# A change to a kernel

A Trainium2 kernel in Tile for eight cores. Each change is traced through the code before it is run; then its result is given, and at the end why.

## The inputs

From the reference program:

~~~python
kernel_name = 'mk_decoder_preln_d1_seqx_r8_2707fd'
~~~

The reference program's inputs, by name, type and shape, before any split over the cores:

~~~text
x: bfloat16 [16, 128, 256]
fside_S2_0: bfloat16 [128]
ctx_2048: bfloat16 [16, 128, 256]
L0_attn_W_Q: bfloat16 [16, 256, 128]
L0_attn_b_Q: bfloat16 [16, 128]
L0_attn_W_K: bfloat16 [16, 256, 128]
L0_attn_b_K: bfloat16 [16, 128]
L0_attn_W_V: bfloat16 [16, 256, 128]
L0_attn_b_V: bfloat16 [16, 128]
L0_attn_W_O: bfloat16 [16, 128, 256]
L0_attn_b_O: bfloat16 [256]
L0_xattn_k: bfloat16 [16, 256]
L0_ffn_gate_w: bfloat16 [16, 256]
L0_ffn_expert_gate_up: bfloat16 [16, 352, 256]
L0_ffn_expert_down: bfloat16 [16, 256, 176]
L0_ffn_shared_gate_up: bfloat16 [1408, 256]
L0_ffn_shared_down: bfloat16 [256, 704]
L0_ffn_shared_gate_vec: bfloat16 [1, 256]
~~~

## The kernel

This version passes the check below.

~~~python
from contextlib import ExitStack
import ml_dtypes
import numpy as np
import concourse.bass as bass
from concourse import mybir
BF = mybir.dt.bfloat16
F32 = mybir.dt.float32
ACT = mybir.ActivationFunctionType
ALU = mybir.AluOpType
AX = mybir.AxisListType
BFN = ml_dtypes.bfloat16
AXES = ("core_a", "core_b", "hbm")
EPS = 1e-5
GROUP = [list(range(8))]
def input_shard_spec():
    return {
        "x": (AXES, None, None),
        "ctx_2048": (AXES, None, None),
        "L0_ffn_expert_gate_up": (AXES, None, None),
        "L0_ffn_shared_gate_up": (AXES, None),
    }
def _tables():
    f = np.arange(64)
    inv = 1.0 / 10000.0 ** (2 * f / 128.0)
    ang = np.outer(inv, np.arange(128))
    s0 = 128.0 ** -0.25
    cos, sin = np.tile(np.cos(ang) * s0, (2, 2)), np.tile(np.sin(ang) * s0, (2, 2))
    rope = np.concatenate([cos, sin, -sin, cos], 1)
    ident = np.eye(128)
    q = np.arange(128) % 64
    mask_a = np.where(np.arange(64)[None, :] <= q[:, None], 0.0, -1e30)
    mask_b = np.where(np.arange(128)[None, :] <= 64 + q[:, None], 0.0, -1e30)
    bd = np.kron(np.eye(16), np.ones((8, 8)))
    z = np.zeros((128, 184))
    for b in range(2):
        for j in range(8):
            z[b * 64 + j * 8:b * 64 + j * 8 + 8, 56 + b * 64 + j] = 1.0
    const = np.concatenate([ident, mask_a, mask_b, bd, z, rope], 1)
    ex = np.kron(np.eye(16), np.ones((1, 8)))
    return const.astype(BFN), ex.astype(BFN)
def kernel(tc, ins, outs):
    nc = tc.nc
    out = outs[0]
    x, ctxi, fside = ins["x"], ins["ctx_2048"], ins["fside_S2_0"]
    WQ, WK, WV, WO = (ins["L0_attn_W_" + s] for s in "QKVO")
    bQ, bK, bV, bO = (ins["L0_attn_b_" + s] for s in "QKVO")
    kx = ins["L0_xattn_k"]
    gw, egu, edn = ins["L0_ffn_gate_w"], ins["L0_ffn_expert_gate_up"], ins["L0_ffn_expert_down"]
    sgu, sdn, svec = ins["L0_ffn_shared_gate_up"], ins["L0_ffn_shared_down"], ins["L0_ffn_shared_gate_vec"]
    const_np, ex_np = _tables()
    const_d = nc.inline_tensor(const_np, name="const_tab")
    exp_d = nc.inline_tensor(ex_np, name="exp_tab")
    kpad_d = nc.dram_tensor("kpad_d", [16, 384], BF)
    sy, pe, ve, sc, gp = nc.sync, nc.tensor, nc.vector, nc.scalar, nc.gpsimd
    with ExitStack() as es:
        P1 = es.enter_context(tc.tile_pool(name="p1", bufs=1))
        W = es.enter_context(tc.tile_pool(name="work", bufs=2))
        PS = es.enter_context(tc.tile_pool(name="ps", bufs=2, space=bass.MemoryType.PSUM))
        xnat = P1.tile([128, 2, 256], BF, name="xnat")
        sy.dma_start(out=xnat[:], in_=x[:, :, :].rearrange("b q c -> q b c"))
        NC = const_np.shape[1]
        const = P1.tile([128, 632], BF, name="const")
        sc.dma_start(out=const[:], in_=const_d[:, 0:632])
        ident = const[:, 0:128]
        mask_a = const[:, 128:192]
        mask_b = const[:, 192:320]
        bd = const[:, 320:448]
        zsel = const[:, 448:632]
        brow2 = P1.tile([8, 2, 256], BF, name="brow2")
        for i, bsrc in enumerate((bQ, bK)):
            sc.dma_start(out=brow2[:, i, :], in_=bsrc[:, :].rearrange("(a b) d -> a (b d)", b=2))
        kf = P1.tile([16, 256], BF, name="kf")
        sc.dma_start(out=kf[:], in_=kx[:, :])
        ropet = P1.tile([128, 1024], BF, name="ropet")
        sc.dma_start(out=ropet[:], in_=const_d[:, 632:1656])
        rope = ropet[:].rearrange("p (e c t) -> p e c t", e=2, c=2)
        kz = P1.tile([16, 384], BF, name="kz")
        gp.memset(kz[:], 0.0)
        gp.tensor_copy(out=kz[:, 0:256], in_=kf[:, 255::-1])
        gp.dma_start(out=kpad_d[:, :], in_=kz[:])
        wqk = [P1.tile([128, 2, 2, 4, 128], BF, name=f"wqk{g}", tag=f"wqk{g}") for g in range(4)]
        wq, wk = [w[:, 0] for w in wqk], [w[:, 1] for w in wqk]
        wv = [P1.tile([128, 4, 2, 128], BF, name=f"wv{g}") for g in range(4)]
        w1r = P1.tile([88, 8, 256], BF, name="w1r", tag="w1r")
        s1r = P1.tile([88, 2, 256], BF, name="s1r")
        def ldqk(dst, src, g):
            for k in range(2):
                sy.dma_start(out=dst[g][:, k],
                             in_=src[g * 4:(g + 1) * 4].rearrange("n (p k) d -> k p n d", k=2)[k])
        def ldv(g):
            sy.dma_start(out=wv[g][:].rearrange("p n k d -> p n (k d)"),
                         in_=WV[g * 4:(g + 1) * 4].rearrange("n (p k) d -> p n (k d)", k=2))
        for h in range(2):
            for g in (2 * h, 2 * h + 1):
                ldqk(wq, WQ, g)
                ldqk(wk, WK, g)
            if h == 0:
                brow = P1.tile([16, 128], BF, name="brow")
                sy.dma_start(out=brow[:], in_=bV[:, :])
            if h == 1:
                sy.dma_start(out=w1r[:], in_=egu[:, :, :].rearrange("e r c -> (e r) c").rearrange("(a p) c -> p a c", p=88))
                sy.dma_start(out=s1r[:], in_=sgu[:, :].rearrange("(a p) c -> p a c", p=88))
            ldv(2 * h)
            ldv(2 * h + 1)
        cx = P1.tile([128, 2, 256], BF, name="cx")
        xres = P1.tile([128, 2, 256], BF, name="xres")
        for dst, src in ((cx, ctxi), (xres, x)):
            for b in range(2):
                sy.dma_start(out=dst[b * 64:(b + 1) * 64], in_=src[b].rearrange("(t q) c -> q t c", t=2))
        fs = P1.tile([128, 2], BF, name="fs")
        for b in range(2):
            sy.dma_start(out=fs[b * 64:(b + 1) * 64, :], in_=fside[:].rearrange("(t q) -> q t", t=2))
        wo = P1.tile([128, 16, 256], BF, name="wo")
        for h in range(2):
            sy.dma_start(out=wo[:, h * 8:(h + 1) * 8], in_=WO[h * 8:(h + 1) * 8].rearrange("n d m -> d n m"))
        bo_r = P1.tile([1, 256], BF, name="bo_r")
        sy.dma_start(out=bo_r[:], in_=bO[:].unsqueeze(0))
        tt = P1.tile([128, 16, 256], BF, name="tt")
        kb = kpad_d[:, :]
        x1r = P1.tile([128, 16, 256], BF, name="x1r")
        for h in range(2):
            sy.dma_start(out=tt[:, h * 8:(h + 1) * 8],
                         in_=bass.AP(tensor=kb.tensor, offset=kb.offset + h * 8 * 384, ap=[[1, 128], [384, 8], [1, 256]]))
        for b in range(2):
            for j in range(8):
                p0 = b * 64 + j * 8
                sy.dma_start(out=x1r[p0:p0 + 8, :, :], in_=ctxi[b].rearrange("(h i) l -> i h l", i=8))
        gr = P1.tile([17, 256], BF, name="gr")
        sy.dma_start(out=gr[0:16, :], in_=gw[:, :])
        sy.dma_start(out=gr[16:17, :], in_=svec[:, :])
        expm = P1.tile([16, 128], BF, name="expm")
        sy.dma_start(out=expm[:], in_=exp_d[:, :])
        w2r = [P1.tile([128, 16, 176], BF, name=f"w2r{hb}", tag=f"wqk{hb}") for hb in range(2)]
        for hb in range(2):
            sy.dma_start(out=w2r[hb][:], in_=edn[:, hb * 128:(hb + 1) * 128, :].rearrange("e p i -> p e i"))
        s2r = P1.tile([128, 2, 704], BF, name="s2r")
        sy.dma_start(out=s2r[:], in_=sdn[:, :].rearrange("(h p) i -> p h i", p=128))
        ones = P1.tile([1, 256], BF, name="ones")
        ve.memset(ones[:], 1.0)
        mhalf = P1.tile([128, 1], F32, name="mhalf")
        gp.memset(mhalf[:], -0.5)
        def layernorm(src, dst):
            st = W.tile([128, 6], F32, tag="lnst", name="lnst")
            mv = W.tile([128, 2], F32, tag="lnmv", name="lnmv")
            ve.bn_stats(out=st[:], in_=src)
            ve.bn_aggr(out=mv[:], in_=st[:])
            r2 = W.tile([128, 1], F32, tag="lnr2", name="lnr2")
            ve.tensor_scalar(out=mv[:, 1:2], in0=mv[:, 1:2], scalar1=EPS, scalar2=None, op0=ALU.add)
            gp.tensor_tensor(out=r2[:], in0=mv[:, 1:2], in1=mhalf[:], op=ALU.pow)
            ve.tensor_scalar(out=dst, in0=src, scalar1=mv[:, 0:1], scalar2=r2[:, 0:1],
                             op0=ALU.subtract, op1=ALU.mult)
        def mtile(shape, tag="m", dt=F32, bufs=None):
            return PS.tile(shape, dt, tag=tag, name="ps_" + tag, **({"bufs": bufs} if bufs else {}))
        bsb = P1.tile([128, 2, 2, 8], F32, name="bsb")
        ptb = mtile([128, 32], "tp", BF)
        for i in range(2):
            for eo in range(2):
                pe.transpose(ptb[:, (i * 2 + eo) * 8:(i * 2 + eo + 1) * 8], brow2[:, i, eo::2], ident[0:8, 0:8])
        ve.tensor_copy(out=bsb[:].rearrange("p a b c -> p (a b c)"), in_=ptb[:])
        xnT = P1.tile([128, 2, 2, 128], BF, name="xnT")
        for b in range(2):
            xn = W.tile([128, 256], BF, tag="xn")
            layernorm(xnat[:, b, :], xn[:])
            pt = mtile([128, 2, 128], "tp", BF)
            for k in range(2):
                pe.transpose(pt[:, k, :], xn[:, k::2], ident)
            ve.tensor_copy(out=xnT[:, :, b, :], in_=pt[:])
        qkr = P1.tile([128, 2, 8, 2, 256], BF, name="qkr")
        qr, kr = qkr[:, 0], qkr[:, 1]
        def proj_qk(pr):
            g, o = pr // 2, (pr % 2) * 2
            for i, wt in enumerate((wq, wk)):
                pq = mtile([128, 2, 256], "acc" if i else "m")
                for eo in range(2):
                    for k in range(2):
                        lw = wt[g][:, k].rearrange("p n d -> p (n d)")[:, o * 128 + eo:(o + 2) * 128:2]
                        pe.matmul(pq[:, eo, :], lhsT=lw, rhs=xnT[:, k].rearrange("p b q -> p (b q)"),
                                  start=(k == 0), stop=(k == 1))
                eo_s = W.tile([128, 2, 256], BF, tag="eo", bufs=3, name="eo")
                for eo in range(2):
                    sc.activation(out=eo_s[:, eo, :], in_=pq[:, eo, :], func=ACT.Identity,
                                  bias=bsb[:, i, eo, pr:pr + 1], scale=1.0)
                ab = W.tile([128, 2, 2, 256], BF, tag="ab", bufs=3, name="ab")
                ve.tensor_tensor(out=ab[:], in0=eo_s[:].unsqueeze(2).to_broadcast([128, 2, 2, 256]), in1=rope,
                                 op=ALU.mult)
                abf = ab[:].rearrange("p e c t -> p e (c t)")
                eng = gp if i == 1 else ve
                eng.tensor_tensor(out=qkr[:, i, pr].rearrange("p c t -> p (c t)"), in0=abf[:, 0], in1=abf[:, 1],
                                  op=ALU.add)
        vs = P1.tile([128, 2, 16, 128], BF, name="vs")
        def proj_v(g):
            for b in range(2):
                pv = mtile([128, 512], "acc" if b else "m")
                for k in range(2):
                    pe.matmul(pv[:], lhsT=xnT[:, k, b, :], rhs=wv[g][:, :, k, :], start=(k == 0), stop=(k == 1))
                (ve.tensor_copy if b else sc.copy)(out=vs[:, b, g * 4:(g + 1) * 4, :], in_=pv[:].rearrange("p (n d) -> p n d", n=4))
        mine_e = P1.tile([128, 4, 352], BF, name="mine_e")
        mine_s = P1.tile([128, 2, 176], BF, name="mine_s")
        w1e = P1.tile([128, 4, 8, 352], BF, name="w1e")
        w1s = P1.tile([128, 2, 1472], BF, name="w1s")
        def shard_w1():
            ve.memset(w1s[:, :, 1408:1472], 0.0)
            for k in range(2):
                pt = mtile([128, 880], "tp", BF)
                for e in range(2):
                    for gu in range(2):
                        for h in range(2):
                            c0 = gu * 352 + e * 176 + h * 88
                            pe.transpose(pt[:, c0:c0 + 88], w1r[:, e * 4 + gu * 2 + h, k * 128:(k + 1) * 128],
                                         ident[0:88, 0:88])
                for h in range(2):
                    pe.transpose(pt[:, 704 + h * 88:792 + h * 88], s1r[:, h, k * 128:(k + 1) * 128],
                                 ident[0:88, 0:88])
                ve.tensor_copy(out=mine_e[:, 2 * k:2 * k + 2, :], in_=pt[:, 0:704].rearrange("p (g f) -> p g f", g=2))
                ve.tensor_copy(out=mine_s[:, k, :], in_=pt[:, 704:880])
            w1s_v = w1s[:, :, 0:1408].rearrange("p k (r f) -> p k r f", r=8)
            with tc.collective(replica_groups=GROUP, shared_outs=[w1e[:], w1s[:]], sems=2) as cc:
                r0, r1 = cc.sems
                i0 = cc.remote_dma_broadcast_einops(w1e[:], mine_e[:], remote_sem=r0, repeat="R p a f -> S p a R f")
                i1 = cc.remote_dma_broadcast_einops(w1s_v, mine_s[:], remote_sem=r1, repeat="R p a f -> S p a R f")
                cc.wait_inc(r0, i0, acquire=[w1e[:]])
                cc.wait_inc(r1, i1, acquire=[w1s[:]])
        zT = P1.tile([128, 2, 16, 128], BF, name="zT")
        def attn_group(t, par, prs):
            nh = len(prs)
            L = 64 * (t + 1)
            ps = mtile([128, nh, L], "s")
            mask = mask_a if t == 0 else mask_b
            pe.matmul(ps[:], lhsT=ident, rhs=mask.unsqueeze(1).to_broadcast([128, nh, L]), start=True, stop=False,
                      skip_group_check=True)
            sl = slice(par * 64, par * 64 + 64)
            for u, pr in enumerate(prs):
                for b in range(2):
                    for c in range(2):
                        q0 = b * 128 + t * 64
                        pe.matmul(ps[b * 64:(b + 1) * 64, u, :], lhsT=qr[sl, pr, c, q0:q0 + 64],
                                  rhs=kr[sl, pr, c, b * 128:b * 128 + L], start=False, stop=(c == 1),
                                  skip_group_check=True)
            nm = W.tile([128, 4], F32, tag="nm", name="nm")
            ve.tensor_reduce(out=nm[:], in_=ps[:], axis=AX.X, op=ALU.max, negate=True)
            p_s = W.tile([128, nh, L], BF, tag="p_s", name="p_s", bufs=2)
            rsum = W.tile([128, 4], F32, tag="rsum", name="rsum")
            for u in range(nh):
                sc.activation(out=p_s[:, u, :], in_=ps[:, u, :], func=ACT.Exp, bias=nm[:, u:u + 1], scale=1.0,
                              accum_out=rsum[:, u:u + 1])
            rinv = W.tile([128, 4], F32, tag="rinv", name="rinv")
            ve.reciprocal(out=rinv[:], in_=rsum[:])
            pn = W.tile([128, nh, L], BF, tag="pn", name="pn")
            gp.tensor_tensor(out=pn[:], in0=p_s[:], in1=rinv[:].unsqueeze(2).to_broadcast([128, nh, L]), op=ALU.mult)
            yield
            ptp = mtile([L, nh, 128], "tp", BF)
            for u in range(nh):
                pe.transpose(ptp[:, u, :], pn[:, u, :], ident)
            pT = W.tile([128, 4, 128], BF, tag="pT", name="pT")
            ve.tensor_copy(out=pT[0:L], in_=ptp[:])
            pz = mtile([128, 4, 128], "m")
            for u in range(4):
                n = prs[u] * 2 + par
                for b in range(2):
                    bs = slice(b * 64, (b + 1) * 64)
                    pe.matmul(pz[:, u, bs], lhsT=vs[0:L, b, n, :], rhs=pT[0:L, u, bs], start=True, stop=True)
            n0 = prs[0] * 2 + par
            sc.copy(out=zT[:, t, n0:n0 + 7:2, :], in_=pz[:])
            yield
        skx = P1.tile([128, 2, 256], BF, name="skx")
        x2T = P1.tile([128, 2, 2, 128], BF, name="x2T")
        x2e = P1.tile([128, 2, 2, 128, 8], BF, name="x2e")
        def ctx_ops(t):
            if True:
                gp.tensor_scalar(out=skx[:, t, :], in0=cx[:, t, :], scalar1=fs[:, t:t + 1], scalar2=None, op0=ALU.mult)
                pt = mtile([128, 2, 128], "tp", BF)
                for mb in range(2):
                    pe.transpose(pt[:, mb, :], cx[:, t, mb * 128:(mb + 1) * 128], ident)
                for mb in range(2):
                    ve.tensor_copy(out=x2T[:, t, mb, :].rearrange("p (h b j) -> p b h j", h=8, b=2),
                                   in_=pt[:, mb].rearrange("p (b h j) -> p b h j", b=2, h=8))
                    gp.tensor_copy(out=x2e[:, t, mb], in_=x2T[:, t, mb, :].unsqueeze(2).to_broadcast([128, 128, 8]))
        bor = P1.tile([1, 256], BF, name="bor")
        bvT = P1.tile([128, 16], BF, name="bvT")
        def bor_ops():
            ptv = mtile([128, 16], "tp", BF)
            pe.transpose(ptv[:], brow[:], ident[0:16, 0:16])
            ve.tensor_copy(out=bvT[:], in_=ptv[:])
            pb = mtile([1, 256], "acc")
            for n in range(16):
                pe.matmul(pb[:], lhsT=bvT[:, n:n + 1], rhs=wo[:, n, :], start=(n == 0), stop=False)
            pe.matmul(pb[:], lhsT=ones[:, 0:1], rhs=bo_r[:], start=False, stop=True)
            ve.tensor_copy(out=bor[:], in_=pb[:])
        h1 = P1.tile([128, 2, 256], F32, name="h1")
        h2 = P1.tile([128, 2, 256], F32, name="h2")
        x3T = P1.tile([128, 2, 2, 128], BF, name="x3T")
        kv = P1.tile([128, 2, 16, 8, 8], BF, name="kv", tag="w1r")
        wmix = P1.tile([128, 2, 4, 128], BF, name="wmix")
        gT = P1.tile([128, 2, 17], BF, name="gT")
        vecb = P1.tile([128, 2, 128], BF, name="vecb")
        def gate_ops():
            pt = mtile([128, 2, 18], "tp", BF)
            for k in range(2):
                pe.transpose(pt[:, k, 0:17], gr[:, k * 128:(k + 1) * 128], ident[0:17, 0:17])
            ve.tensor_copy(out=gT[:], in_=pt[:, :, 0:17])
            ve.tensor_copy(out=vecb[:], in_=gT[:, :, 16:17].to_broadcast([128, 2, 128]))
        def hyena(t):
            po = mtile([128, 256], "acc")
            pe.matmul(po[:], lhsT=ones[:, 0:128], rhs=bor[:], start=True, stop=False)
            for n in range(16):
                pe.matmul(po[:], lhsT=zT[:, t, n, :], rhs=wo[:, n, :], start=False, stop=(n == 15))
            ve.tensor_tensor(out=h1[:, t, :], in0=po[:], in1=xres[:, t, :], op=ALU.add)
            v = W.tile([128, 256], BF, tag="v", name="v")
            layernorm(h1[:, t, :], v[:])
            yield
            pt = mtile([128, 2, 128], "tp", BF)
            for mb in range(2):
                pe.transpose(pt[:, mb, :], v[:, mb * 128:(mb + 1) * 128], ident)
            vT = W.tile([128, 2, 128], BF, tag="vT", name="vT")
            for mb in range(2):
                sc.copy(out=vT[:, mb, :].rearrange("p (h b i) -> p b h i", h=8, b=2),
                        in_=pt[:, mb].rearrange("p (b h i) -> p b h i", b=2, h=8))
                ve.tensor_tensor(
                    out=kv[:, mb], in0=x2e[:, t, mb].rearrange("p (a j) i -> p a j i", j=8),
                    in1=vT[:, mb, :].rearrange("p (a i) -> p a i", i=8).unsqueeze(2).to_broadcast([128, 16, 8, 8]),
                    op=ALU.mult)
            sx = W.tile([128, 256], BF, tag="sx", name="sx")
            gp.tensor_tensor(out=sx[:], in0=v[:], in1=skx[:, t, :], op=ALU.mult)
            pd = mtile([128, 256], "m")
            pe.matmul(pd[:], lhsT=bd, rhs=sx[:], start=True, stop=True)
            skc = W.tile([128, 256], BF, tag="skc", name="skc")
            ve.tensor_tensor(out=skc[:], in0=pd[:], in1=cx[:, t, :], op=ALU.mult)
            yield
            pacc = mtile([128, 256], "acc")
            kvv = kv[:].rearrange("p m (h b) j i -> p m h (b j i)", b=2)
            for hh in range(4):
                py = mtile([128, 2, 256], "m")
                for u in range(2):
                    h = hh * 2 + u
                    hg = t * 8 + h
                    pe.matmul(py[:, u, :], lhsT=kvv[:, 0, h, :], rhs=tt[:, hg, 255::-1], start=True, stop=False)
                    pe.matmul(py[:, u, 128:256], lhsT=kvv[:, 1, h, :], rhs=tt[:, hg, 255:127:-1], start=False,
                              stop=True)
                yx = W.tile([128, 2, 256], BF, tag="yx", name="yx")
                ve.tensor_tensor(out=yx[:], in0=py[:], in1=x1r[:, t * 8 + hh * 2:t * 8 + hh * 2 + 2, :], op=ALU.mult)
                for u in range(2):
                    h = hh * 2 + u
                    pe.matmul(pacc[:], lhsT=zsel[:, 56 - 8 * h:184 - 8 * h], rhs=yx[:, u, :], start=(h == 0),
                              stop=False)
                yield
            pe.matmul(pacc[:], lhsT=ident, rhs=skc[:], start=False, stop=True)
            ve.tensor_tensor(out=h2[:, t, :], in0=pacc[:], in1=h1[:, t, :], op=ALU.add)
            x3 = W.tile([128, 256], BF, tag="x3", name="x3")
            layernorm(h2[:, t, :], x3[:])
            pt = mtile([128, 2, 128], "tp", BF)
            for k in range(2):
                pe.transpose(pt[:, k, :], x3[:, k * 128:(k + 1) * 128], ident)
            ve.tensor_copy(out=x3T[:, t], in_=pt[:])
            yield
            pl = mtile([128, 16], "acc")
            for k in range(2):
                pe.matmul(pl[:], lhsT=x3T[:, t, k, :], rhs=gT[:, k, 0:16], start=(k == 0), stop=(k == 1))
            m8 = W.tile([128, 8], F32, tag="m8", name="m8")
            ve.max(out=m8[:], in_=pl[:])
            nh_ = W.tile([128, 1], F32, tag="nh", name="nh")
            ve.tensor_scalar(out=nh_[:], in0=m8[:, 0:1], scalar1=-0.5, scalar2=None, op0=ALU.mult)
            tx = W.tile([128, 16], F32, tag="tx", name="tx")
            sc.activation(out=tx[:], in_=pl[:], func=ACT.Tanh, bias=nh_[:, 0:1], scale=0.5)
            td = W.tile([128, 16], F32, tag="td", name="td")
            ve.tensor_scalar(out=td[:], in0=tx[:], scalar1=-1.0, scalar2=1.0, op0=ALU.mult, op1=ALU.add)
            ex = W.tile([128, 16], F32, tag="ex", name="ex")
            ve.reciprocal(out=td[:], in_=td[:])
            ve.scalar_tensor_tensor(out=ex[:], in0=tx[:], scalar=1.0, in1=td[:], op0=ALU.add, op1=ALU.mult)
            em = W.tile([128, 16], F32, tag="em", name="em")
            es_ = W.tile([128, 1], F32, tag="es", name="es")
            ve.scalar_tensor_tensor(out=em[:], in0=pl[:], scalar=m8[:, 3:4], in1=ex[:], op0=ALU.is_ge, op1=ALU.mult,
                                    accum_out=es_[:])
            cw = W.tile([128, 16], BF, tag="cw", name="cw")
            er = W.tile([128, 1], F32, tag="er", name="er")
            ve.reciprocal(out=er[:], in_=es_[:])
            ve.tensor_scalar(out=cw[:], in0=em[:], scalar1=er[:, 0:1], scalar2=None, op0=ALU.mult)
            ptc = mtile([16, 128], "tp", BF)
            pe.transpose(ptc[:], cw[:], ident)
            cwT = W.tile([16, 128], BF, tag="cwT", name="cwT")
            ve.tensor_copy(out=cwT[:], in_=ptc[:])
            pc = mtile([128, 2, 128], "acc")
            pe.matmul(pc[:, 0, :], lhsT=expm[:], rhs=cwT[:], start=True, stop=True)
            for k in range(2):
                pe.matmul(pc[:, 1, :], lhsT=vecb[:, k, :], rhs=x3T[:, t, k, :], start=(k == 0), stop=(k == 1))
            ve.tensor_copy(out=wmix[:, t, 0:2, :], in_=pc[:, 0:1, :].to_broadcast([128, 2, 128]))
            th = W.tile([128, 128], F32, tag="th", name="th")
            sc.activation(out=th[:], in_=pc[:, 1, :], func=ACT.Tanh, scale=0.5)
            ve.tensor_scalar(out=wmix[:, t, 2:4, :], in0=th[:].unsqueeze(1).to_broadcast([128, 2, 128]),
                             scalar1=0.5, scalar2=0.5, op0=ALU.mult, op1=ALU.add)
            yield
        w2T = P1.tile([128, 28, 256], BF, name="w2T", tag="w2T")
        def w2_ops():
            gp.memset(w2T[64:128, 27, :], 0.0)
            for j0 in range(0, 28, 2):
                pt = mtile([128, 2, 256], "tp", BF)
                for q in range(2):
                    j = j0 + q
                    for hb in range(2):
                        hs = slice(hb * 128, (hb + 1) * 128)
                        if j < 22:
                            src = w2r[hb][:].rearrange("p e (r j) -> p (e r) j", j=22)[:, :, j]
                            pe.transpose(pt[:, q, hs], src, ident)
                        elif j < 27:
                            pe.transpose(pt[:, q, hs], s2r[:, hb, (j - 22) * 128:(j - 21) * 128], ident)
                        else:
                            pe.transpose(pt[0:64, q, hs], s2r[:, hb, 640:704], ident)
                cp = sc.copy
                if j0 < 26:
                    cp(out=w2T[:, j0:j0 + 2, :], in_=pt[:])
                else:
                    cp(out=w2T[:, j0, :], in_=pt[:, 0, :])
                    cp(out=w2T[0:64, j0 + 1, :], in_=pt[0:64, 1, :])
                if j0 % 4 == 2:
                    yield
        def ffn(t):
            py2 = mtile([128, 256], "acc")
            yield
            for j0 in range(0, 28, 4):
                pgt = mtile([128, 4, 128], "m")
                put = mtile([128, 4, 128], "s")
                for gu, dstp in enumerate((pgt, put)):
                    for q in range(4):
                        j = j0 + q
                        for k in range(2):
                            if j < 22:
                                lw = w1e[:, 2 * k + gu].rearrange("p r f -> p (r f)")[:, j::22]
                            else:
                                c0 = gu * 704 + (j - 22) * 128
                                lw = w1s[:, k, c0:c0 + 128]
                            pe.matmul(dstp[:, q, :], lhsT=lw, rhs=x3T[:, t, k, :], start=(k == 0), stop=(k == 1))
                sg = W.tile([128, 4, 128], BF, tag="sg", name="sg")
                sc.activation(out=sg[:], in_=pgt[:], func=ACT.Silu)
                s2 = W.tile([128, 4, 128], BF, tag="s2", name="s2")
                if j0 < 20:
                    wb = wmix[:, t, 0:1, :].to_broadcast([128, 4, 128])
                elif j0 == 20:
                    wb = wmix[:, t]
                else:
                    wb = wmix[:, t, 2:3, :].to_broadcast([128, 4, 128])
                ve.tensor_tensor(out=s2[:], in0=sg[:], in1=wb, op=ALU.mult)
                hT = W.tile([128, 4, 128], BF, tag="hT", name="hT", bufs=3)
                ve.tensor_tensor(out=hT[:], in0=put[:], in1=s2[:], op=ALU.mult)
                for q in range(4):
                    j = j0 + q
                    pe.matmul(py2[:], lhsT=hT[:, q, :], rhs=w2T[:, j, :], start=(j == 0), stop=(j == 27))
                yield
            mine = P1.tile([128, 256], BF, name=f"mine{t}")
            every = P1.tile([128, 8, 256], BF, name=f"every{t}", tag=f"wqk{2 + t}")
            ve.tensor_tensor(out=mine[:], in0=py2[:], in1=h2[:, t, :], op=ALU.add)
            with tc.collective(replica_groups=GROUP, shared_outs=[every[:]], sems=1) as cc:
                (recv,) = cc.sems
                inc = cc.remote_dma_broadcast_einops(every[:], mine[:], remote_sem=recv, repeat="R p f -> S p R f")
                cc.wait_inc(recv, inc, acquire=[every[:]])
            for b in range(2):
                dst = out[:, t * 64:(t + 1) * 64, :].rearrange("(r b) q f -> b q r f", b=2)[b]
                sy.dma_start(out=dst, in_=every[b * 64:(b + 1) * 64, :, :])
            yield
        def step(g, n=1):
            for _ in range(n):
                next(g, None)
        at = {(t, i): attn_group(t, i % 2, [0, 1, 2, 3] if i < 2 else [4, 5, 6, 7]) for t in range(2) for i in range(4)}
        for pr in range(4):
            proj_qk(pr)
        proj_v(0)
        proj_qk(4)
        proj_v(1)
        step(at[0, 0])
        proj_qk(5)
        step(at[0, 1])
        step(at[0, 0])
        proj_qk(6)
        step(at[0, 1])
        proj_qk(7)
        proj_v(2)
        step(at[0, 2])
        shard_w1()
        step(at[0, 3])
        proj_v(3)
        ctx_ops(0)
        step(at[0, 2])
        step(at[0, 3])
        bor_ops()
        step(at[1, 0])
        h0, h1_, w2, f0, f1 = hyena(0), hyena(1), w2_ops(), ffn(0), ffn(1)
        step(h0)
        step(at[1, 1])
        step(at[1, 0])
        step(h0)
        ctx_ops(1)
        step(at[1, 2])
        step(at[1, 1])
        step(h0, 2)
        step(at[1, 3])
        step(at[1, 2])
        step(h0, 2)
        step(at[1, 3])
        gate_ops()
        step(h1_)
        step(h0)
        step(w2)
        step(h0)
        step(w2, 2)
        step(h1_)
        step(f0, 2)
        step(w2)
        for _ in range(8):
            step(h1_)
            step(f0)
            step(w2)
        step(w2, 9)
        step(f0, 9)
        step(h1_, 9)
        step(f1, 20)
~~~

## The check

Each version is built for the chip and then run in the instruction-level simulator with its race detector on. The run must end, and the outputs must be finite and agree with the reference within bounds. A version can fail by a data race, a semaphore race, a deadlock, NaN or inf, wrong values, a read of memory that it has not written, or a refusal by the build. The simulator fills memory that was never written with NaN and refuses most reads of bytes that still belong to an earlier tile. Tile gives a tile its slot at its first write; tiles of one tag take their slots in the order in which the code first writes them, while other ready work may be reordered; a deadlock over slots is found when the kernel is built.

## Change 1, to the kernel above

~~~diff
--- before.py
+++ after.py
@@ -18,6 +18,8 @@
         "ctx_2048": (AXES, None, None),
         "L0_ffn_expert_gate_up": (AXES, None, None),
         "L0_ffn_shared_gate_up": (AXES, None),
+        "L0_ffn_expert_down": (None, AXES, None),
+        "L0_ffn_shared_down": (AXES, None),
     }
 def _tables():
     f = np.arange(64)
@@ -98,6 +100,10 @@
                 brow = P1.tile([16, 128], BF, name="brow")
                 sy.dma_start(out=brow[:], in_=bV[:, :])
             if h == 1:
+                w2sh = P1.tile([32, 3520], BF, name="w2sh", tag="x1r")
+                sy.dma_start(out=w2sh[:, 0:2816].rearrange("p (e i) -> p e i", e=16),
+                             in_=edn[:, :, :].rearrange("e p i -> p e i"))
+                sy.dma_start(out=w2sh[:, 2816:3520], in_=sdn[:, :])
                 sy.dma_start(out=w1r[:], in_=egu[:, :, :].rearrange("e r c -> (e r) c").rearrange("(a p) c -> p a c", p=88))
                 sy.dma_start(out=s1r[:], in_=sgu[:, :].rearrange("(a p) c -> p a c", p=88))
             ldv(2 * h)
@@ -117,7 +123,7 @@
         sy.dma_start(out=bo_r[:], in_=bO[:].unsqueeze(0))
         tt = P1.tile([128, 16, 256], BF, name="tt")
         kb = kpad_d[:, :]
-        x1r = P1.tile([128, 16, 256], BF, name="x1r")
+        x1r = P1.tile([128, 16, 256], BF, name="x1r", tag="x1r")
         for h in range(2):
             sy.dma_start(out=tt[:, h * 8:(h + 1) * 8],
                          in_=bass.AP(tensor=kb.tensor, offset=kb.offset + h * 8 * 384, ap=[[1, 128], [384, 8], [1, 256]]))
@@ -130,11 +136,6 @@
         sy.dma_start(out=gr[16:17, :], in_=svec[:, :])
         expm = P1.tile([16, 128], BF, name="expm")
         sy.dma_start(out=expm[:], in_=exp_d[:, :])
-        w2r = [P1.tile([128, 16, 176], BF, name=f"w2r{hb}", tag=f"wqk{hb}") for hb in range(2)]
-        for hb in range(2):
-            sy.dma_start(out=w2r[hb][:], in_=edn[:, hb * 128:(hb + 1) * 128, :].rearrange("e p i -> p e i"))
-        s2r = P1.tile([128, 2, 704], BF, name="s2r")
-        sy.dma_start(out=s2r[:], in_=sdn[:, :].rearrange("(h p) i -> p h i", p=128))
         ones = P1.tile([1, 256], BF, name="ones")
         ve.memset(ones[:], 1.0)
         mhalf = P1.tile([128, 1], F32, name="mhalf")
@@ -149,10 +150,10 @@
             gp.tensor_tensor(out=r2[:], in0=mv[:, 1:2], in1=mhalf[:], op=ALU.pow)
             ve.tensor_scalar(out=dst, in0=src, scalar1=mv[:, 0:1], scalar2=r2[:, 0:1],
                              op0=ALU.subtract, op1=ALU.mult)
-        def mtile(shape, tag="m", dt=F32, bufs=None):
-            return PS.tile(shape, dt, tag=tag, name="ps_" + tag, **({"bufs": bufs} if bufs else {}))
+        def mtile(shape, tag="m", dt=F32):
+            return PS.tile(shape, dt, tag=tag, name="ps_" + tag, bufs=1 if tag in ("tpa", "tph") else 2)
         bsb = P1.tile([128, 2, 2, 8], F32, name="bsb")
-        ptb = mtile([128, 32], "tp", BF)
+        ptb = mtile([128, 32], "tph", BF)
         for i in range(2):
             for eo in range(2):
                 pe.transpose(ptb[:, (i * 2 + eo) * 8:(i * 2 + eo + 1) * 8], brow2[:, i, eo::2], ident[0:8, 0:8])
@@ -161,7 +162,7 @@
         for b in range(2):
             xn = W.tile([128, 256], BF, tag="xn")
             layernorm(xnat[:, b, :], xn[:])
-            pt = mtile([128, 2, 128], "tp", BF)
+            pt = mtile([128, 2, 128], "tph", BF)
             for k in range(2):
                 pe.transpose(pt[:, k, :], xn[:, k::2], ident)
             ve.tensor_copy(out=xnT[:, :, b, :], in_=pt[:])
@@ -198,10 +199,13 @@
         mine_s = P1.tile([128, 2, 176], BF, name="mine_s")
         w1e = P1.tile([128, 4, 8, 352], BF, name="w1e")
         w1s = P1.tile([128, 2, 1472], BF, name="w1s")
-        def shard_w1():
+        mine_d = P1.tile([128, 28, 32], BF, name="mine_d")
+        w2T = P1.tile([128, 8, 28, 32], BF, name="w2T")
+        def shard_w():
+            gp.memset(mine_d[64:128, 27, :], 0.0)
             ve.memset(w1s[:, :, 1408:1472], 0.0)
             for k in range(2):
-                pt = mtile([128, 880], "tp", BF)
+                pt = mtile([128, 880], "tpa", BF)
                 for e in range(2):
                     for gu in range(2):
                         for h in range(2):
@@ -213,13 +217,22 @@
                                  ident[0:88, 0:88])
                 ve.tensor_copy(out=mine_e[:, 2 * k:2 * k + 2, :], in_=pt[:, 0:704].rearrange("p (g f) -> p g f", g=2))
                 ve.tensor_copy(out=mine_s[:, k, :], in_=pt[:, 704:880])
+            pt = mtile([128, 28, 32], "tpa", BF)
+            for j in range(28):
+                n = 64 if j == 27 else 128
+                src = w2sh[:, j:2816:22] if j < 22 else w2sh[:, 2816 + (j - 22) * 128:2816 + (j - 22) * 128 + n]
+                pe.transpose(pt[0:n, j, :], src, ident[0:32, 0:32])
+            ve.tensor_copy(out=mine_d[:, 0:27, :], in_=pt[:, 0:27, :])
+            ve.tensor_copy(out=mine_d[0:64, 27, :], in_=pt[0:64, 27, :])
             w1s_v = w1s[:, :, 0:1408].rearrange("p k (r f) -> p k r f", r=8)
-            with tc.collective(replica_groups=GROUP, shared_outs=[w1e[:], w1s[:]], sems=2) as cc:
-                r0, r1 = cc.sems
+            with tc.collective(replica_groups=GROUP, shared_outs=[w1e[:], w1s[:], w2T[:]], sems=3) as cc:
+                r0, r1, r2 = cc.sems
                 i0 = cc.remote_dma_broadcast_einops(w1e[:], mine_e[:], remote_sem=r0, repeat="R p a f -> S p a R f")
                 i1 = cc.remote_dma_broadcast_einops(w1s_v, mine_s[:], remote_sem=r1, repeat="R p a f -> S p a R f")
+                i2 = cc.remote_dma_broadcast_einops(w2T[:], mine_d[:], remote_sem=r2, repeat="R p a f -> S p R a f")
                 cc.wait_inc(r0, i0, acquire=[w1e[:]])
                 cc.wait_inc(r1, i1, acquire=[w1s[:]])
+                cc.wait_inc(r2, i2, acquire=[w2T[:]])
         zT = P1.tile([128, 2, 16, 128], BF, name="zT")
         def attn_group(t, par, prs):
             nh = len(prs)
@@ -248,12 +261,12 @@
             pn = W.tile([128, nh, L], BF, tag="pn", name="pn")
             gp.tensor_tensor(out=pn[:], in0=p_s[:], in1=rinv[:].unsqueeze(2).to_broadcast([128, nh, L]), op=ALU.mult)
             yield
-            ptp = mtile([L, nh, 128], "tp", BF)
+            ptp = mtile([L, nh, 128], "tpa", BF)
             for u in range(nh):
                 pe.transpose(ptp[:, u, :], pn[:, u, :], ident)
             pT = W.tile([128, 4, 128], BF, tag="pT", name="pT")
             ve.tensor_copy(out=pT[0:L], in_=ptp[:])
-            pz = mtile([128, 4, 128], "m")
+            pz = mtile([128, 4, 128], "s" if t else "m")
             for u in range(4):
                 n = prs[u] * 2 + par
                 for b in range(2):
@@ -268,7 +281,7 @@
         def ctx_ops(t):
             if True:
                 gp.tensor_scalar(out=skx[:, t, :], in0=cx[:, t, :], scalar1=fs[:, t:t + 1], scalar2=None, op0=ALU.mult)
-                pt = mtile([128, 2, 128], "tp", BF)
+                pt = mtile([128, 2, 128], "tph", BF)
                 for mb in range(2):
                     pe.transpose(pt[:, mb, :], cx[:, t, mb * 128:(mb + 1) * 128], ident)
                 for mb in range(2):
@@ -278,7 +291,7 @@
         bor = P1.tile([1, 256], BF, name="bor")
         bvT = P1.tile([128, 16], BF, name="bvT")
         def bor_ops():
-            ptv = mtile([128, 16], "tp", BF)
+            ptv = mtile([128, 16], "tph", BF)
             pe.transpose(ptv[:], brow[:], ident[0:16, 0:16])
             ve.tensor_copy(out=bvT[:], in_=ptv[:])
             pb = mtile([1, 256], "acc")
@@ -294,21 +307,22 @@
         gT = P1.tile([128, 2, 17], BF, name="gT")
         vecb = P1.tile([128, 2, 128], BF, name="vecb")
         def gate_ops():
-            pt = mtile([128, 2, 18], "tp", BF)
+            pt = mtile([128, 2, 18], "tph", BF)
             for k in range(2):
                 pe.transpose(pt[:, k, 0:17], gr[:, k * 128:(k + 1) * 128], ident[0:17, 0:17])
             ve.tensor_copy(out=gT[:], in_=pt[:, :, 0:17])
             ve.tensor_copy(out=vecb[:], in_=gT[:, :, 16:17].to_broadcast([128, 2, 128]))
         def hyena(t):
             po = mtile([128, 256], "acc")
-            pe.matmul(po[:], lhsT=ones[:, 0:128], rhs=bor[:], start=True, stop=False)
-            for n in range(16):
-                pe.matmul(po[:], lhsT=zT[:, t, n, :], rhs=wo[:, n, :], start=False, stop=(n == 15))
+            for i in range(16):
+                n = (i // 8) * 8 + (i % 4) * 2 + (i // 4) % 2
+                pe.matmul(po[:], lhsT=zT[:, t, n, :], rhs=wo[:, n, :], start=(i == 0), stop=False)
+            pe.matmul(po[:], lhsT=ones[:, 0:128], rhs=bor[:], start=False, stop=True)
             ve.tensor_tensor(out=h1[:, t, :], in0=po[:], in1=xres[:, t, :], op=ALU.add)
             v = W.tile([128, 256], BF, tag="v", name="v")
             layernorm(h1[:, t, :], v[:])
             yield
-            pt = mtile([128, 2, 128], "tp", BF)
+            pt = mtile([128, 2, 128], "tph", BF)
             for mb in range(2):
                 pe.transpose(pt[:, mb, :], v[:, mb * 128:(mb + 1) * 128], ident)
             vT = W.tile([128, 2, 128], BF, tag="vT", name="vT")
@@ -321,7 +335,7 @@
                     op=ALU.mult)
             sx = W.tile([128, 256], BF, tag="sx", name="sx")
             gp.tensor_tensor(out=sx[:], in0=v[:], in1=skx[:, t, :], op=ALU.mult)
-            pd = mtile([128, 256], "m")
+            pd = mtile([128, 256], "tpa" if t else "m")
             pe.matmul(pd[:], lhsT=bd, rhs=sx[:], start=True, stop=True)
             skc = W.tile([128, 256], BF, tag="skc", name="skc")
             ve.tensor_tensor(out=skc[:], in0=pd[:], in1=cx[:, t, :], op=ALU.mult)
@@ -329,7 +343,7 @@
             pacc = mtile([128, 256], "acc")
             kvv = kv[:].rearrange("p m (h b) j i -> p m h (b j i)", b=2)
             for hh in range(4):
-                py = mtile([128, 2, 256], "m")
+                py = mtile([128, 2, 256], ("acc" if hh % 2 else "tpa") if t else "m")
                 for u in range(2):
                     h = hh * 2 + u
                     hg = t * 8 + h
@@ -347,7 +361,7 @@
             ve.tensor_tensor(out=h2[:, t, :], in0=pacc[:], in1=h1[:, t, :], op=ALU.add)
             x3 = W.tile([128, 256], BF, tag="x3", name="x3")
             layernorm(h2[:, t, :], x3[:])
-            pt = mtile([128, 2, 128], "tp", BF)
+            pt = mtile([128, 2, 128], "tph", BF)
             for k in range(2):
                 pe.transpose(pt[:, k, :], x3[:, k * 128:(k + 1) * 128], ident)
             ve.tensor_copy(out=x3T[:, t], in_=pt[:])
@@ -374,7 +388,7 @@
             er = W.tile([128, 1], F32, tag="er", name="er")
             ve.reciprocal(out=er[:], in_=es_[:])
             ve.tensor_scalar(out=cw[:], in0=em[:], scalar1=er[:, 0:1], scalar2=None, op0=ALU.mult)
-            ptc = mtile([16, 128], "tp", BF)
+            ptc = mtile([16, 128], "tph", BF)
             pe.transpose(ptc[:], cw[:], ident)
             cwT = W.tile([16, 128], BF, tag="cwT", name="cwT")
             ve.tensor_copy(out=cwT[:], in_=ptc[:])
@@ -388,30 +402,6 @@
             ve.tensor_scalar(out=wmix[:, t, 2:4, :], in0=th[:].unsqueeze(1).to_broadcast([128, 2, 128]),
                              scalar1=0.5, scalar2=0.5, op0=ALU.mult, op1=ALU.add)
             yield
-        w2T = P1.tile([128, 28, 256], BF, name="w2T", tag="w2T")
-        def w2_ops():
-            gp.memset(w2T[64:128, 27, :], 0.0)
-            for j0 in range(0, 28, 2):
-                pt = mtile([128, 2, 256], "tp", BF)
-                for q in range(2):
-                    j = j0 + q
-                    for hb in range(2):
-                        hs = slice(hb * 128, (hb + 1) * 128)
-                        if j < 22:
-                            src = w2r[hb][:].rearrange("p e (r j) -> p (e r) j", j=22)[:, :, j]
-                            pe.transpose(pt[:, q, hs], src, ident)
-                        elif j < 27:
-                            pe.transpose(pt[:, q, hs], s2r[:, hb, (j - 22) * 128:(j - 21) * 128], ident)
-                        else:
-                            pe.transpose(pt[0:64, q, hs], s2r[:, hb, 640:704], ident)
-                cp = sc.copy
-                if j0 < 26:
-                    cp(out=w2T[:, j0:j0 + 2, :], in_=pt[:])
-                else:
-                    cp(out=w2T[:, j0, :], in_=pt[:, 0, :])
-                    cp(out=w2T[0:64, j0 + 1, :], in_=pt[0:64, 1, :])
-                if j0 % 4 == 2:
-                    yield
         def ffn(t):
             py2 = mtile([128, 256], "acc")
             yield
@@ -430,19 +420,19 @@
                             pe.matmul(dstp[:, q, :], lhsT=lw, rhs=x3T[:, t, k, :], start=(k == 0), stop=(k == 1))
                 sg = W.tile([128, 4, 128], BF, tag="sg", name="sg")
                 sc.activation(out=sg[:], in_=pgt[:], func=ACT.Silu)
-                s2 = W.tile([128, 4, 128], BF, tag="s2", name="s2")
+                s2 = W.tile([128, 4, 128], BF, tag="s2", name="s2", bufs=3)
+                ve.tensor_tensor(out=s2[:], in0=put[:], in1=sg[:], op=ALU.mult)
                 if j0 < 20:
                     wb = wmix[:, t, 0:1, :].to_broadcast([128, 4, 128])
                 elif j0 == 20:
                     wb = wmix[:, t]
                 else:
                     wb = wmix[:, t, 2:3, :].to_broadcast([128, 4, 128])
-                ve.tensor_tensor(out=s2[:], in0=sg[:], in1=wb, op=ALU.mult)
-                hT = W.tile([128, 4, 128], BF, tag="hT", name="hT", bufs=3)
-                ve.tensor_tensor(out=hT[:], in0=put[:], in1=s2[:], op=ALU.mult)
+                hT = W.tile([128, 4, 128], BF, tag="hT", name="hT", bufs=4)
+                ve.tensor_tensor(out=hT[:], in0=s2[:], in1=wb, op=ALU.mult)
                 for q in range(4):
                     j = j0 + q
-                    pe.matmul(py2[:], lhsT=hT[:, q, :], rhs=w2T[:, j, :], start=(j == 0), stop=(j == 27))
+                    pe.matmul(py2[:], lhsT=hT[:, q, :], rhs=w2T[:, :, j, :], start=(j == 0), stop=(j == 27))
                 yield
             mine = P1.tile([128, 256], BF, name=f"mine{t}")
             every = P1.tile([128, 8, 256], BF, name=f"every{t}", tag=f"wqk{2 + t}")
@@ -459,55 +449,44 @@
             for _ in range(n):
                 next(g, None)
         at = {(t, i): attn_group(t, i % 2, [0, 1, 2, 3] if i < 2 else [4, 5, 6, 7]) for t in range(2) for i in range(4)}
+        h0, h1_, f0, f1 = hyena(0), hyena(1), ffn(0), ffn(1)
         for pr in range(4):
             proj_qk(pr)
+        proj_qk(4)
         proj_v(0)
-        proj_qk(4)
+        proj_qk(5)
         proj_v(1)
+        proj_qk(6)
         step(at[0, 0])
-        proj_qk(5)
+        proj_qk(7)
         step(at[0, 1])
+        proj_v(2)
+        proj_v(3)
+        step(at[0, 2])
         step(at[0, 0])
-        proj_qk(6)
+        step(at[0, 3])
         step(at[0, 1])
-        proj_qk(7)
-        proj_v(2)
-        step(at[0, 2])
-        shard_w1()
-        step(at[0, 3])
-        proj_v(3)
         ctx_ops(0)
+        shard_w()
         step(at[0, 2])
         step(at[0, 3])
         bor_ops()
+        gate_ops()
         step(at[1, 0])
-        h0, h1_, w2, f0, f1 = hyena(0), hyena(1), w2_ops(), ffn(0), ffn(1)
-        step(h0)
         step(at[1, 1])
+        step(h0, 3)
         step(at[1, 0])
-        step(h0)
-        ctx_ops(1)
         step(at[1, 2])
         step(at[1, 1])
-        step(h0, 2)
+        step(h0, 4)
         step(at[1, 3])
         step(at[1, 2])
-        step(h0, 2)
+        step(h0, 1)
         step(at[1, 3])
-        gate_ops()
-        step(h1_)
-        step(h0)
-        step(w2)
-        step(h0)
-        step(w2, 2)
-        step(h1_)
-        step(f0, 2)
-        step(w2)
-        for _ in range(8):
-            step(h1_)
-            step(f0)
-            step(w2)
-        step(w2, 9)
+        ctx_ops(1)
+        step(h0, 9)
+        step(h1_, 7)
+        step(f0, 4)
+        step(h1_, 9)
         step(f0, 9)
-        step(h1_, 9)
         step(f1, 20)
~~~

### Trace

1. Hunks in order.
- Shard spec: `L0_ffn_expert_down` split on its middle axis, `L0_ffn_shared_down` on its first.
- New `w2sh` [32, 3520], sharing tag `x1r` with `x1r`; `w2r` and `s2r` go.
- PSUM tag `tp` (2 banks) becomes `tpa` and `tph` (1 each).
- `shard_w` adds 28 transposes, `mine_d`, and a third broadcast into `w2T` [128, 8, 28, 32].
- `pz` takes "s" for t=1; `pd` and `py` take `tpa`/`acc` for t=1.
- `hyena` reorders the `po` sum, with `bor` last.
- `w2_ops` goes; `ffn` multiplies `put` by `sg` first, with `s2` bufs 3 and `hT` bufs 4, and reads `w2T[:, :, j, :]`.
- The step schedule is rewritten.

2. Shapes of the shards. 256 rows over 8 cores gives `edn` [16, 32, 176] and `sdn` [32, 704]. `w2sh[:, 0:2816]` viewed `p e i` is [32, 16, 176], which matches; 2816+704 = 3520. Every column is written.

3. Are the transposes the old layout? For j=0, `w2sh[:, 0:2816:22]` has 128 columns; j=21 also has 128, ending at 2815. Column p*22+j lands on partition p, as in the old `(e r) j` view and as `[:, j::22]` in the gate/up weights. j=22 takes 2816..2943; j=26 takes 3328..3455; j=27 takes 3456..3519 with n=64. `pt` is 28*32*2 = 1792 bytes, within a 2 KiB bank. Each run is 32 bf16 on a word boundary, so the Trainium skill's PSUM page on paired 2-byte transposes puts each element in place.

4. Is anything unwritten in `mine_d`? Chunks 0..26 are copied whole; chunk 27 gets partitions 0:64 from `pt[0:64, 27, :]`, and 64:128 from `gp.memset`. The copies never read `pt[64:128, 27]`. The remote pattern `S p R a f` matches [128, 8, 28, 32]; `w2T[:, :, j, :]` yields columns 32r+c, the original row 32r+c. That relies on rank order R following AXES, the order that the expert weights and `expm` also need. Values agree.

5. Is the collective ordered? `r2` belongs to `i2` only, and `cc.wait_inc(r2, i2, acquire=[w2T[:]])` precedes every `ffn` read. `w2T` has its own tag with no earlier owner, and no local engine writes it. No two waits share a semaphore.

6. Slot `x1r`: `x1r` is 8192 bytes, `w2sh` 7040. `w2sh` is loaded first. The `x1r` loads wait until the `w2sh` transposes finish. Could those transposes need something queued on sync behind `x1r`? They need `w2sh`, `w1r`, `s1r` and `ident`. PE work ahead of them needs the q, k, v weights and `cx`, and the projections' `x`; all are issued ahead of `x1r` or on the scalar queue. `gr`, `svec` and `expm` come behind, used in `gate_ops` and later, after `shard_w`. There is no cycle. First reader of `x1r` is h0's hh=0, after `shard_w`.

7. PSUM total: m 2, acc 2, s 2, tpa 1, tph 1 = 8 banks. `tph` tiles are each written by PE and drained by a copy before the next is written, never nested. For `tpa`: ptp00, ptp01, three in `shard_w`, ptp02, ptp03, four for t=1, then `pd`, `py0`, `py2`, each drained before the next needs it.

8. Does `acc` run out in h1? `po` frees at h1's add. hh=0 uses `py` in tpa, then `pacc` is first written. hh=1 puts `py` in the other acc slot, drained by `yx`; hh=3 reuses it. `step(h1_, 7)` ends after `x3T` with both free. f0 then holds `py2` from its first matmul; h1's `pl` takes the other slot, drained by the gate arithmetic, then `pc` reuses it. f1's `py2` follows. The two-slot pool suffices.

9. Does "s" suffice for t=1? ps10 and ps11 are drained by exp before pz10; ps12, pz11, ps13, pz12, pz13 follow in turn, each with an independent reader.

10. SBUF `pn` has 2 slots, yet the schedule runs at00, at01, at02 first halves before at00's second. Do three live tiles deadlock? The pn02 write on gp waits for the PE transposes of pn00. Ahead of those, PE has ps02's matmuls, needing exp00's release and the q and k of pairs 4..7, and projections whose K adds precede pn02 on gp (the Q adds are on DVE). PE does not wait on pn02. Copy pT00 on DVE sits behind rinv02, which needs exp02, which needs p_s00's slot, freed by pn00. Next pn03 waits for the transposes of pn01; ptp01 needs pT00, and ps03 needs a drained slot. All proceed. Later p_s10 needs p_s02, freed by pn02. This is a stall, without a cycle.

11. `hyena` order: i=0..3 gives n=0,2,4,6; i=4..7 gives 1,3,5,7; i=8..15 gives 8,10,12,14,9,11,13,15: every head once. Start is at i=0 and the `bor` matmul closes the sum. `bor` is written by `bor_ops` before h0.

12. Schedule coverage. All at[0,i] have two steps before h0; all at[1,i] have two before h1_. h0 gets 3+4+1+9 steps; its gate part follows `gate_ops`. `ctx_ops(1)` precedes h1_. f0 starts after h0's wmix; f1 starts after h1_ finishes. `kv` reuses w1r's slot after `shard_w`; h1 rewrites it after h0's matmuls, in one tracked tile.

13. `ffn` operands: `put` is the sole PSUM input to the first DVE multiply; the second has two SBUF inputs at partition 0. The product is commutative apart from bf16 rounding. Space: minus 2816 (`s2r`), minus 2*1536 (wqk0/1 shrink from 5632 to 4096), plus 1792 (`mine_d`), plus 2048 (`s2`, `hT`): a net decrease.

14. No fault is found. The riskiest new access is the `x1r` load into w2sh's slot together with the third live `pn`; steps 6 and 10 show each wait ending on work independent of it. What remains is the builder's acceptance of the middle-axis shard and third broadcast, which no printed line opposes. The forecast is a pass.

Verdict before the run: it passes the check (chance of passing: 84 in 100).

### Result

The version passed the check.

## Why change 1 passed

A near version read memory that it had not written, or went out of bounds:

~~~text
concourse.bass_interp.WorkerFailure: Worker process crashed during simulation: 3 (exit code 1), 5 (exit code 1), 7 (exit code 1)
Worker 3 raised RuntimeError: Attempt to read data for sbuf tensor gT_251 (id: 64) accessed memory that's uninitialized
(The other workers' errors are in this exception's `raised`, and on stderr.)
~~~

From that version to this one:

~~~diff
--- before.py
+++ after.py
@@ -472,4 +472,5 @@
         step(at[0, 3])
         bor_ops()
+        gate_ops()
         step(at[1, 0])
         step(at[1, 1])
@@ -484,5 +485,4 @@
         step(at[1, 3])
         ctx_ops(1)
-        gate_ops()
         step(h0, 9)
         step(h1_, 7)
~~~

The easiest place to break was the gate part of `hyena(0)`. Its generator yields after the `v` layernorm, after `skc`, four times in the `hh` loop, and after `x3T`, so seven yields come before the eighth segment. That segment opens with `pl`, whose matmul reads `gT[:, k, 0:16]`, and later reads `vecb`. The schedule gives `step(h0, 3)`, `step(h0, 4)`, then `step(h0, 1)`: the eighth segment is that last call, which comes ahead of `ctx_ops(1)`.

Here `gate_ops()` stands right after `bor_ops()`, so both writes are in the program before that read. The near version called `gate_ops()` only after `ctx_ops(1)`, three calls after the `step(h0, 1)` that holds the read. Its message names `gT_251` as uninitialized, which fits the `pl` matmul. The deciding rule comes from the code and the message: a read emitted before its write gets no dependency on it, and the simulator refuses a matmul's read of unwritten bytes.

The shared slot `x1r` holds because every input of the `w2sh` transposes is loaded either ahead of the `x1r` loads on the sync queue or, for `ident`, on the scalar queue, so the `x1r` loads can wait for those transposes without a cycle. `w2T` is guarded by `acquire=[w2T[:]]`, which makes this core's later reads wait for the count on `r2`.

On a chip. No chip run of this version is shown, and a pass in the simulator leaves that open.

The trace in hindsight. The forecast was right. The deciding step is 12, "its gate part follows `gate_ops`": true, but given without counting the seven yields that put the `gT` read in `step(h0, 1)`. Step 14 ranked the `x1r` slot and the third `pn` as riskiest; the near version broke at `gT` instead. Steps 6 and 10 on those slots hold when retraced. The run settles the doubt in step 14 over the middle-axis shard and the third broadcast, and it supports step 4's reliance on rank order, which rested on the existing expert weights.

To carry over. When a change reschedules generators by hand, count the yields to find which `step` call holds each first read, and check that the call writing that tile comes earlier in the code.
